# A change to a kernel

A Trainium2 kernel in raw Bass. Each change is traced through the code before it is run; then its result is given, and at the end why.

## The inputs

The reference program's inputs, by name, type and shape:

~~~text
x: float32 [32, 128, 256]
ctx_1024: float32 [32, 128, 256]
g_xattn: float32 [1]
g_ffn: float32 [1]
L0_xattn_Wi: float32 [256, 256]
L0_xattn_bi: float32 [256]
L0_xattn_Wg: float32 [256, 256]
L0_xattn_bg: float32 [256]
L0_xattn_A: float32 [256, 256]
L0_xattn_Bm: float32 [256, 256]
L0_xattn_Wo: float32 [256, 256]
L0_xattn_bo: float32 [256]
L0_xattn_decay: float32 [1, 16, 1]
L0_ffn_w_shared_in: float32 [256, 512]
L0_ffn_w_shared_out: float32 [256, 256]
L0_ffn_w1_shared: float32 [256, 512]
L0_ffn_w2: float32 [8, 256, 256]
L0_ffn_w_gate: float32 [256, 8]
L0_ffn_gate_bias: float32 [8]
~~~

## The kernel

This version passes the check below. Parts that the changes do not touch are left out, as marked.

~~~python
from contextlib import ExitStack
import concourse.bass as bass
from concourse import mybir
F32 = mybir.dt.float32
F32R = mybir.dt.float32r
F16 = mybir.dt.float16
ALU = mybir.AluOpType
ACT = mybir.ActivationFunctionType
AX_X = mybir.AxisListType.X
P = 128
B, S, D = 32, 128, 256
KC = D // P
BLOCKS = P // 32
HEADS = 16
E = 8
STEPS = 8
HALVES = 2
J = STEPS // HALVES
TOK = STEPS * B
TILES = S // STEPS
EPS = 1e-5
WARMUP = 6
PSCALE = 256.0
def gated_layer(nc, x, ctx_in, g_xattn, g_ffn, Wi, bi, Wg, bg, A, Bm, Wo, bo, decay,
                w_shared_in, w_shared_out, w1_shared, w2, w_gate, gate_bias, out):
    with ExitStack() as stack:
        def sb(name, shape, dt=F32):
            return stack.enter_context(nc.sbuf_tensor(name, shape, dt))
        def two(name, shape, dt=F32):
            return [sb(f"{name}{n}", shape, dt) for n in range(2)]
        def one(name, shape, dt=F32):
            return [sb(name, shape, dt)] * 2
        def sem(name):
            return stack.enter_context(nc.semaphore(name))
# ... lines 35 to 42 left out
        BmT = sb("BmT", [P, KC, D])
        split = {}
        for n in ("inp", "gate", "bm", "a", "wo", "so"):
            split[n] = (sb(f"{n}_hi", [P, KC, D], F32R), sb(f"{n}_lo", [P, KC, D], F32R))
        for n in ("sh", "w1"):
            split[n] = (sb(f"{n}_hi", [P, KC, 2 * D], F32R), sb(f"{n}_lo", [P, KC, 2 * D], F32R))
        split["w2"] = (sb("w2_hi", [P, KC, E, D], F32R), sb("w2_lo", [P, KC, E, D], F32R))
        wgate_s = sb("wgate_s", [P, KC, BLOCKS, 32], F32R)
        raw_w2 = [raw_sq[n] for n in ("Wi", "Wg", "Bm", "A")] + [WgT, BmT, sb("raw_w2", [P, KC, D]), raw_sq["Wo"]]
        a16 = (sb("a16_hi", [P, KC, D], F16), sb("a16_lo", [P, KC, D], F16))
        bm_bias = sb("bm_bias", [P, KC, TOK])
        ident = sb("ident", [P, P])
# ... lines 55 to 128 left out
        rec = [stack.enter_context(nc.psum_tensor(f"rec{n}", [P, KC, TOK], F32)) for n in range(2)]
        bank = [stack.enter_context(nc.psum_tensor(f"bank{n}", [P, 512], F32)) for n in range(6)]
# ... lines 131 to 137 left out
        setup_pe = sem("setup_pe")
        setup_dve = sem("setup_dve")
        setup_act = sem("setup_act")
        wide_hi = sem("wide_hi")
        wide_lo = sem("wide_lo")
# ... lines 143 to 149 left out
        gt_ready, inp_ready, cn_ready, cn_hi, cn_lo = (sem(n) for n in ("gt_ready", "inp_ready", "cn_ready", "cn_hi_ready", "cn_lo_ready"))
        bias_in = sem("bias_in")
        bm_done = sem("bm_done")
        ac_done = sem("ac_done")
# ... lines 154 to 178 left out
        BIASES = 16 * 2
        SMALL = 16 * 4
        B_TX, B_WO, B_SO, B_INP, B_GATE, B_T2, B_LG = 1, 4, 0, 2, 3, 0, 3
        B_SHA, B_SHB, B_W1A, B_W1B = 0, 1, 4, 5
        B_PAIR = [4, 1, 2, 4, 5, 3, 5, 1]
        def halves(ap):
            return ap.rearrange("p (s b j) -> p s b j", s=HALVES, b=B)
        def by_time(ap):
            return ap.rearrange("p b (j s) -> p s b j", s=HALVES)
        def step_of(t3, t):
            return t3[:, :, :].rearrange("p c (s b j) -> p c s b j", s=HALVES, b=B)[:, :, t % HALVES, :, t // HALVES]
        def flat(t3):
            return t3.rearrange("p a b -> p (a b)")
        class Static:
            static = True
            def n(self, m):
                return m + 1
            def steps(self, m, t):
                return STEPS * m + t
            def dma(self, m):
                return 16 * (m // 2 + 1)
            def pairs(self, m, n):
                return E * m + n + 1
            def context(self, m):
                return 16 * BLOCKS * (m // 2 + 1)
            def has(self, m):
                return 0 <= m < TILES
            def tile(self, m):
                return m
        class Looped:
            static = False
            def __init__(self, eng, reg):
                self.eng, self.reg, self.known = eng, reg, {}
            def kept(self, key, value):
                if key not in self.known:
                    self.known[key] = self.eng.snap(value)
                return self.known[key]
            def n(self, m):
                return self.kept(("n", m), self.reg * 2 + (m + 1))
            def steps(self, m, t):
                return self.kept(("steps", m, t), self.reg * (2 * STEPS) + (STEPS * m + t))
            def dma(self, m):
                return self.kept(("dma", m // 2), self.reg * 16 + 16 * (m // 2 + 1))
            def pairs(self, m, n):
                return self.kept(("pairs", m, n), self.reg * (2 * E) + (E * m + n + 1))
            def context(self, m):
                return self.kept(("context", m // 2), self.reg * (16 * BLOCKS) + 16 * BLOCKS * (m // 2 + 1))
            def has(self, m):
                return True
            def tile(self, m):
                return self.reg * 2 + m
        FIRST_FULL, LAST_FULL = 3, TILES - 4
        TAIL = range(LAST_FULL + 1, TILES + 3)
        def run(eng, iteration):
            for i in range(1, FIRST_FULL):
                iteration(i, Static())
            with eng.Fori(FIRST_FULL // 2, LAST_FULL // 2) as reg:
                k = Looped(eng, reg)
                iteration(1, k)
                iteration(2, k)
            for i in TAIL:
                iteration(i, Static())
        first = Static()
        block = stack.enter_context(nc.Block())
        @block.sync
        def _(sp):
            def part(t2):
                return t2[:, :].rearrange("(b j) e -> b j e", j=J)
            def load_x(m, k):
                sp.dma_start(x_sb[m % 2][:, :], x_tiles[k.tile(m)]).then_inc(x_in[m % 2], 16)
            def load_xr(i, k):
                sp.dma_start(xr_sb[i % 2][:, :], x_tiles[k.tile(i)]).then_inc(xr_in[i % 2], 16)
            def load_c(m, k):
                for i in range(BLOCKS):
                    sp.dma_start(c_sb[m % 2][32 * i:32 * (i + 1), :, :], c_tiles[k.tile(m), i]).then_inc(c_in[m % 2], 16)
            def square(n, w):
                sp.dma_start(raw_sq[n][:, :, :], w.rearrange("(k p) i -> p k i", p=P)).then_inc(load[n], 16)
# ... lines 256 to 285 left out
            def iteration(i, k):
# ... lines 287 to 298 left out
                if k.has(i - 3):
                    sp.wait_ge(pair_used[E - 1], k.n(i - 3))
                    sp.dma_start(o_tiles[k.tile(i - 3)], acc[(i - 3) % 2][:, :, :].rearrange("p s d -> p (s d)")).then_inc(out_done[(i - 3) % 2], 16)
# ... lines 302 to 305 left out
        def _(pe):
            def transposed(dst, src):
                for kr in range(KC):
                    for kc in range(KC):
                        last = pe.transpose(dst[:, kc * D + kr * P:kc * D + (kr + 1) * P],
                                            src[:, kr, kc * P:(kc + 1) * P], ident[:, :])
                return last
            def composed(dst, right):
                for kc in range(KC):
                    for mk in range(KC):
                        last = pe.matmul(dst[:, kc * D:(kc + 1) * D], raw_sq["Wi"][:, mk, kc * P:(kc + 1) * P],
                                         right[:, mk, :], start=(kc == 0 and mk == 0), stop=(mk == KC - 1),
                                         skip_group_check=True)
                return last
            def feature_product(dst, n, acts, start, col=0, done=None):
                w_hi, w_lo = split[n]
                a_hi, a_lo = acts
                first = start
# ... lines 324 to 332 left out
            def token_product(dst, w, acts, s, start):
                a_hi, a_lo = acts
                first = start
                for kc in range(KC):
                    for a, part in ((a_hi, 0), (a_hi, 1), (a_lo, 0)):
                        last = pe.matmul(dst, a[:, kc, s * P:(s + 1) * P], w(part, kc), start=first,
                                         stop=(kc == KC - 1 and a is a_lo), skip_group_check=True)
                        first = False
                return last
            def recurrence(i, t, k):
                if not k.has(i):
                    return
                o = step_of(rec[i % 2], t)
                pe.wait_ge(uh_ready[t], k.n(i))
                for oc in range(KC):
                    for kc in range(KC):
                        for w in a16:
                            pe.matmul(o[:, oc, :], w[:, kc, oc * P:(oc + 1) * P], u_hi[t % 2][:, kc, :],
                                      start=False, stop=False, skip_group_check=True)
                pe.wait_ge(ul_ready[t], k.n(i))
                for oc in range(KC):
                    for kc in range(KC):
                        last = pe.matmul(o[:, oc, :], a16[0][:, kc, oc * P:(oc + 1) * P], u_lo[t % 2][:, kc, :],
                                         start=False, stop=(kc == KC - 1), skip_group_check=True)
                last.then_inc(sum_done[t], 1)
            def pair(n, m, k):
                q, s = n // 2, n % 2
                if k.static and m == 0:
                    pe.wait_ge(w2_lo, 2 * q + 2)
                last = token_product(bank[B_PAIR[n]][:, :],
                                     lambda part, kc: split["w2"][part][:, kc, 2 * q:2 * q + 2, :].rearrange("p e c -> p (e c)"),
                                     hid_s[m % 2], s, True)
                last.then_inc(pair_done[n], 1)
            def kept_warm(n):
                for _ in range(n):
                    pe.matmul(bank[5][:, 0:P], ident[:, :], ident[:, :], start=True, stop=True)
            def x_transposed(a, k):
                if not k.has(a):
                    return
                if k.has(a - 3):
                    pe.wait_ge(hs_ready, k.n(a - 3))
                pe.wait_ge(xn1_ready, k.n(a))
                for s in range(HALVES):
                    for kc in range(KC):
                        last = pe.transpose(bank[B_TX][:, kc * TOK + s * P:kc * TOK + (s + 1) * P],
                                            xn1[a % 2][:, s, kc * P:(kc + 1) * P], ident[:, :])
                last.then_inc(tx_done, 1)
            def x1_transposed(c, k):
                if not k.has(c):
                    return
                if k.has(c - 1):
                    pe.wait_ge(acc_ready, k.n(c - 1))
                pe.wait_ge(xn2_ready, k.n(c))
                for s in range(HALVES):
                    for kc in range(KC):
                        last = pe.transpose(bank[B_T2][:, kc * TOK + s * P:kc * TOK + (s + 1) * P],
                                            xn2[c % 2][:, s, kc * P:(kc + 1) * P], ident[:, :])
                last.then_inc(t2_done, 1)
            def inp_product(a, k):
                if not k.has(a):
                    return
                if k.has(a - 4):
                    pe.wait_ge(pair_used[2], k.n(a - 4))
                pe.wait_ge(ret_hi, k.n(a))
                pe.wait_ge(ret_lo, k.n(a))
                feature_product(bank[B_INP], "inp", ret_s[a % 2], True).then_inc(inp_done, 1)
            def gate_product(a, k):
                if not k.has(a):
                    return
                if k.has(a - 4):
                    pe.wait_ge(pair_used[5], k.n(a - 4))
                feature_product(bank[B_GATE], "gate", ret_s[a % 2], True).then_inc(gate_done, 1)
            def addend_bm(a, k):
                if not k.has(a):
                    return
                pe.wait_ge(bias_in, k.n(a))
                rec_flat = flat(rec[a % 2][:, :, :])
                feature_product(rec_flat, "bm", ret_s[a % 2], False).then_inc(bm_done, 1)
            def addend_a(a, k):
                if not k.has(a):
                    return
                pe.wait_ge(cn_hi, k.n(a))
                pe.wait_ge(cn_lo, k.n(a))
                feature_product(flat(rec[a % 2][:, :, :]), "a", cn_s[a % 2], False).then_inc(ac_done, 1)
            pe.wait_ge(consts, 1)
            for n in range(WARMUP):
                at = slice((n * P) % (KC * TOK), (n * P) % (KC * TOK) + P)
                pe.matmul(flat(rec[0][:, :, :])[:, at], ident[:, :], ident[:, :], start=(n == 0),
                          stop=(n == WARMUP - 1), skip_group_check=True)
            pe.wait_ge(load["Wi"], 16)
            transposed(bank[3], raw_sq["Wi"]).then_inc(setup_pe, 1)
            pe.wait_ge(load["Wg"], 16)
            transposed(bank[4], raw_sq["Wg"]).then_inc(setup_pe, 1)
            pe.wait_ge(load["Bm"], 16)
            transposed(bank[5], raw_sq["Bm"]).then_inc(setup_pe, 1)
            x_transposed(0, first)
            pe.wait_ge(setup_act, 3)
            composed(flat(rec[1][:, :, :]), WgT).then_inc(setup_pe, 1)
            pe.wait_ge(setup_dve, 2)
            inp_product(0, first)
            pe.wait_ge(load["biases"], BIASES)
            pe.wait_ge(setup_act, 4)
            for n, m in enumerate((WgT, BmT)):
                for oc in range(KC):
                    for mk in range(KC):
                        last = pe.matmul(bank[4][:, n * KC + oc:n * KC + oc + 1], m[:, mk, oc * P:(oc + 1) * P],
                                         cols[:, mk:mk + 1], start=(n == 0 and oc == 0 and mk == 0),
                                         stop=(mk == KC - 1), skip_group_check=True)
            last.then_inc(setup_pe, 1)
            pe.wait_ge(setup_dve, 3)
            gate_product(0, first)
            pe.wait_ge(load["A"], 16)
            transposed(bank[5], raw_sq["A"]).then_inc(setup_pe, 1)
            composed(flat(rec[1][:, :, :]), BmT).then_inc(setup_pe, 1)
            x_transposed(1, first)
            pe.wait_ge(load["Wo"], 16)
            pe.wait_ge(setup_dve, 6)
            transposed(bank[4], raw_sq["Wo"]).then_inc(setup_pe, 1)
            pe.wait_ge(setup_dve, 8)
            addend_bm(0, first)
            addend_a(0, first)
            pe.wait_ge(setup_dve, 9)
            recurrence(0, 0, first)
            inp_product(1, first)
            recurrence(0, 1, first)
            gate_product(1, first)
            recurrence(0, 2, first)
            recurrence(0, 3, first)
            addend_bm(1, first)
            recurrence(0, 4, first)
            x_transposed(2, first)
            recurrence(0, 5, first)
            addend_a(1, first)
            recurrence(0, 6, first)
            recurrence(0, 7, first)
            inp_product(2, first)
            def iteration(i, k):
                a, c, d, e = i + 1, i - 1, i - 2, i - 3
                ahead = k.static and i == 1
                recurrence(i, 0, k)
                if ahead:
                    gate_product(a, k)
                else:
                    x_transposed(a, k)
                if k.has(e):
                    if k.has(d):
                        pe.wait_ge(lg_ready, k.n(d))
                    else:
                        pe.wait_ge(pair_used[5], k.n(e - 1))
                    pair(5, e, k)
                recurrence(i, 1, k)
                if k.has(c):
                    if k.has(d):
                        pe.wait_ge(sil_w_ready, k.n(d))
                    pe.wait_ge(st_hi, k.n(c))
                    pe.wait_ge(st_lo, k.n(c))
                    for s in range(HALVES):
                        last = token_product(bank[B_WO][:, s * D:(s + 1) * D],
                                             lambda part, kc: split["wo"][part][:, kc, :], st_s[c % 2], s, s == 0)
                    last.then_inc(wo_done, 1)
                if k.has(e):
                    if k.has(d):
                        pe.wait_ge(hid_ready, k.n(d))
                    else:
                        pe.wait_ge(pair_used[4], k.n(e))
                    pair(6, e, k)
                recurrence(i, 2, k)
                if ahead:
                    addend_bm(a, k)
                if k.has(d):
                    if k.static and d == 0:
                        pe.wait_ge(so_split, 1)
                    pe.wait_ge(hs_hi, k.n(d))
                    pe.wait_ge(hs_lo, k.n(d))
                    for s in range(HALVES):
                        last = token_product(bank[B_SO][:, s * D:(s + 1) * D],
                                             lambda part, kc: split["so"][part][:, kc, :], hs_s, s, s == 0)
                    last.then_inc(so_done, 1)
                if k.has(e):
                    if k.has(a):
                        pe.wait_ge(ret_ready, k.n(a))
                    if not k.has(d):
                        pe.wait_ge(pair_used[1], k.n(e))
                    pair(7, e, k)
                recurrence(i, 3, k)
                if ahead:
                    kept_warm(3)
                if k.has(d):
                    if k.has(c):
                        pe.wait_ge(x1_ready, k.n(c))
                    pe.wait_ge(hid_hi, k.n(d))
                    pe.wait_ge(hid_lo, k.n(d))
                    pair(0, d, k)
                if not ahead:
                    inp_product(a, k)
                    gate_product(a, k)
                recurrence(i, 4, k)
                if ahead:
                    addend_a(a, k)
                else:
                    addend_bm(a, k)
                if k.has(d):
                    if k.has(e):
                        pe.wait_ge(pair_used[7], k.n(e))
                    pair(1, d, k)
                if not ahead:
                    x1_transposed(c, k)
                recurrence(i, 5, k)
                if ahead:
                    kept_warm(2)
                    x1_transposed(c, k)
# ... lines 544 to 577 left out
                if not ahead:
                    addend_a(a, k)
                if k.has(c):
                    if k.has(d):
# ... lines 582 to 592 left out
        def _(act):
            def tanh_step(i, t, k):
                if k.has(i):
                    if t == 0 and k.has(i - 2):
                        act.wait_ge(st_lo, k.n(i - 2))
                    act.wait_ge(sum_done[t], k.n(i))
                    act.activation(step_of(state[i % 2], t), step_of(rec[i % 2], t), ACT.Tanh,
                                   scale=1.0 / PSCALE).then_inc(st_ready[t], 1)
            def context_squares(a, k):
                if not k.has(a):
                    return
                act.wait_ge(turned, k.n(a))
                if k.has(a - 1):
                    act.wait_ge(r_ready, k.n(a - 1))
                    act.copy(c2[a % 2][:, :, :, 0], r[(a - 1) % 2][:, :, :, STEPS])
                for kc in range(KC):
                    last = act.activation(c2[a % 2][:, kc, :, 1:STEPS + 1],
                                          c_turned[:, :, :].rearrange("p (t k) b -> p k b t", k=KC)[:, kc], ACT.Square)
                last.then_inc(c2_ready, 1)
            def bias_set(a, k):
                if not k.has(a):
                    return
                if k.static and a == 0:
                    act.wait_ge(setup_dve, 6)
                if k.static and a == 1:
                    act.wait_ge(setup_dve, 8)
                if k.has(a - 2):
                    act.wait_ge(st_ready[STEPS - 1], k.n(a - 2))
                act.copy(flat(rec[a % 2][:, :, :]), flat(bm_bias[:, :, :])).then_inc(bias_in, 1)
            def ret_high(a, k):
                if not k.has(a):
                    return
                act.wait_ge(ret_ready, k.n(a))
                if k.has(a - 1):
                    act.wait_ge(bm_done, k.n(a - 1))
                act.copy(flat(ret_s[a % 2][0][:, :, :]), flat(ret[a % 2][:, :, :])).then_inc(ret_hi, 1)
            def inp_biased(a, k):
                if not k.has(a):
                    return
                act.wait_ge(inp_done, k.n(a))
                if k.has(a - 1):
                    act.wait_ge(cn_ready, k.n(a - 1))
                for kc in range(KC):
                    last = act.activation(inp[a % 2][:, kc, :], bank[B_INP][:, kc * TOK:(kc + 1) * TOK],
                                          ACT.Identity, bias=cols[:, kc:kc + 1])
                last.then_inc(inp_ready, 1)
            def gate_tanh(a, k):
                if not k.has(a):
                    return
                act.wait_ge(gate_done, k.n(a))
                if k.has(a - 2):
                    act.wait_ge(uh_ready[STEPS - 1], k.n(a - 2))
                for kc in range(KC):
                    last = act.activation(gt[a % 2][:, kc, :], bank[B_GATE][:, kc * TOK:(kc + 1) * TOK],
                                          ACT.Tanh, bias=half_gate_bias[:, kc:kc + 1], scale=0.5)
                last.then_inc(gt_ready, 1)
            def cn_high(a, k):
                if not k.has(a):
                    return
                act.wait_ge(cn_ready, k.n(a))
                if k.has(a - 1):
                    act.wait_ge(ac_done, k.n(a - 1))
                act.copy(flat(cn_s[a % 2][0][:, :, :]), flat(cn[a % 2][:, :, :])).then_inc(cn_hi, 1)
            def x_normalised(f, k):
                if not k.has(f):
                    return
                act.wait_ge(ln1_shift, k.n(f))
                if k.has(f - 1):
                    act.wait_ge(tx_done, k.n(f - 1))
                for s in range(HALVES):
                    last = act.activation(xn1[f % 2][:, s, :], x_sb[f % 2][:, s * D:(s + 1) * D], ACT.Identity,
                                          bias=nr1[f % 2][:, s:s + 1], scale=rs1[f % 2][:, s:s + 1])
                last.then_inc(xn1_ready, 1)
            def x1_normalised(c, k):
                if not k.has(c):
                    return
                act.wait_ge(ln2_shift, k.n(c))
                if k.has(c - 1):
                    act.wait_ge(t2_done, k.n(c - 1))
                for s in range(HALVES):
                    last = act.activation(xn2[c % 2][:, s, :], x1[c % 2][:, s, :], ACT.Identity,
                                          bias=nr2[c % 2][:, s:s + 1], scale=rs2[c % 2][:, s:s + 1])
                last.then_inc(xn2_ready, 1)
            def w2_high(e):
                act.wait_ge(load["w2"], 16 * E)
                act.copy(split["w2"][0][:, :, e, :], raw_w2[e][:, :, :]).then_inc(ffn2_hi, 1)
            act.wait_ge(consts, 1)
            act.activation(tgf[:, :], minus_half[:, 0:1], ACT.Silu).then_inc(setup_act, 1)
            x_normalised(0, first)
            context_squares(0, first)
            act.wait_ge(setup_pe, 1)
            act.copy(flat(split["inp"][0][:, :, :]), bank[3][:, :]).then_inc(setup_act, 1)
            act.wait_ge(setup_pe, 2)
            act.copy(flat(WgT[:, :, :]), bank[4][:, :]).then_inc(setup_act, 1)
            act.wait_ge(setup_pe, 3)
            act.mul(flat(BmT[:, :, :]), bank[5][:, :], PSCALE).then_inc(setup_act, 1)
            ret_high(0, first)
            act.wait_ge(setup_pe, 4)
            act.copy(flat(split["gate"][0][:, :, :]), flat(rec[1][:, :, :])).then_inc(setup_act, 1)
            x_normalised(1, first)
            act.wait_ge(load["biases"], BIASES)
            inp_biased(0, first)
            bias_set(0, first)
            act.wait_ge(setup_dve, 5)
            gate_tanh(0, first)
            act.wait_ge(setup_pe, 6)
            act.mul(flat(split["a"][0][:, :, :]), bank[5][:, :], -0.5 * PSCALE).then_inc(setup_act, 1)
            act.mul(flat(a16[0][:, :, :]), bank[5][:, :], 0.5 * PSCALE).then_inc(setup_act, 1)
            cn_high(0, first)
            act.wait_ge(setup_pe, 7)
            act.copy(flat(split["bm"][0][:, :, :]), flat(rec[1][:, :, :])).then_inc(setup_act, 1)
            context_squares(1, first)
            bias_set(1, first)
            ret_high(1, first)
            act.wait_ge(load["small"], SMALL)
            act.activation(tgx[:, :], gx[:, :], ACT.Tanh)
            act.wait_ge(setup_act, 1)
            act.activation(tgf[:, :], gf[:, :], ACT.Tanh).then_inc(setup_act, 1)
            tanh_step(0, 0, first)
            act.wait_ge(load["sh"], 16)
            act.copy(flat(split["sh"][0][:, :, :]), flat(raw_wide["sh"][:, :, :])).then_inc(wide_hi, 1)
            tanh_step(0, 1, first)
            inp_biased(1, first)
            tanh_step(0, 2, first)
            gate_tanh(1, first)
            tanh_step(0, 3, first)
            cn_high(1, first)
            x_normalised(2, first)
            tanh_step(0, 4, first)
            context_squares(2, first)
            act.wait_ge(load["wgate"], 16)
            act.wait_ge(setup_dve, 1)
            act.copy(wgate_s[:, :, :, 0:E], raw_wgate[:, :, :].unsqueeze(2).to_broadcast([P, KC, BLOCKS, E])).then_inc(wide_hi, 1)
            tanh_step(0, 5, first)
            act.wait_ge(load["w1"], 16)
            act.copy(flat(split["w1"][0][:, :, :]), flat(raw_wide["w1"][:, :, :])).then_inc(wide_hi, 1)
            tanh_step(0, 6, first)
            ret_high(2, first)
            act.wait_ge(setup_pe, 8)
            act.wait_ge(setup_act, 9)
            act.mul(flat(split["wo"][0][:, :, :]), bank[4][:, :], tgx[:, 0:1]).then_inc(setup_act, 1)
            tanh_step(0, 7, first)
            act.wait_ge(load["so"], 16)
            act.mul(flat(split["so"][0][:, :, :]), flat(raw_sq["so"][:, :, :]), tgf[:, 0:1]).then_inc(ffn2_hi, 1)
            w2_high(0)
            def iteration(i, k):
                a, c, d, f = i + 1, i - 1, i - 2, i + 2
                ahead = k.static and i == 1
                if k.has(c):
                    if k.has(c - 1):
                        act.wait_ge(wo_done, k.n(c - 1))
                    act.wait_ge(st_ready[STEPS - 1], k.n(c))
                    act.copy(flat(st_s[c % 2][0][:, :, :]), flat(state[c % 2][:, :, :])).then_inc(st_hi, 1)
                tanh_step(i, 0, k)
                if ahead:
                    inp_biased(a, k)
                if k.has(d):
                    act.wait_ge(w1_done, k.n(d))
                    if k.has(i - 3):
                        act.wait_ge(hid_ready, k.n(i - 3))
                    act.activation(flat(sil_w[:, :, :]), bank[B_W1A][:, :], ACT.Silu).then_inc(sil_w_ready, 1)
                    if k.has(i - 3):
                        act.wait_ge(so_done, k.n(i - 3))
                    act.wait_ge(hs_ready, k.n(d))
                    act.copy(flat(hs_s[0][:, :, :]), flat(hs[:, :, :])).then_inc(hs_hi, 1)
                tanh_step(i, 1, k)
                if ahead:
                    gate_tanh(a, k)
                else:
                    context_squares(a, k)
                bias_set(a, k)
                if k.has(d):
                    act.wait_ge(hid_ready, k.n(d))
                    if k.has(d - 2):
                        act.wait_ge(pair_done[E - 1], k.n(d - 2))
                    act.copy(flat(hid_s[d % 2][0][:, :, :]), flat(hid[:, :, :])).then_inc(hid_hi, 1)
                if ahead:
                    w2_high(1)
                tanh_step(i, 2, k)
                if ahead:
                    cn_high(a, k)
                if not ahead:
                    ret_high(a, k)
                if k.has(d):
                    act.wait_ge(ld_ready, k.n(d))
                    if k.has(d - 1):
                        act.wait_ge(numden, k.n(d - 1))
                    act.activation(flat(lt[:, :, :]), flat(ld[:, :, :]), ACT.Tanh, scale=0.5).then_inc(lt_ready, 1)
                if ahead:
                    w2_high(2)
                tanh_step(i, 3, k)
                if not ahead:
                    x1_normalised(c, k)
                if ahead:
                    w2_high(3)
                tanh_step(i, 4, k)
                if ahead:
                    x1_normalised(c, k)
                if not ahead:
                    inp_biased(a, k)
                    gate_tanh(a, k)
                if ahead:
                    w2_high(4)
# ... lines 796 to 819 left out
        def _(dve):
            def low(n, whole, hi, signal):
                dve.tensor_tensor(n, whole, hi.bitcast(F32), ALU.subtract).then_inc(signal, 1)
            def gated_state(i, t, k):
                if not k.has(i):
                    return
                m, t_next = (i, t + 1) if t + 1 < STEPS else (i + 1, 0)
                if not k.has(m):
                    return
                p = t_next % 2
                old, gate = step_of(state[i % 2], t), step_of(gt[m % 2], t_next)
                if t_next == 0:
                    dve.wait_ge(gt_ready, k.n(m))
                dve.wait_ge(st_ready[t], k.n(i))
                dve.scalar_tensor_tensor(out=u_hi[p][:, :, :], in0=gate, scalar=1.0, in1=old,
                                         op0=ALU.add, op1=ALU.mult).then_inc(uh_ready[t_next], 1)
                dve.scalar_tensor_tensor(out=u_full[p][:, :, :], in0=gate, scalar=1.0, in1=old,
                                         op0=ALU.add, op1=ALU.mult).then_inc(uf_ready, 1)
                dve.wait_ge(uf_ready, k.steps(m, t_next))
                dve.tensor_tensor(u_lo[p][:, :, :], u_full[p][:, :, :], u_hi[p][:, :, :],
                                  ALU.subtract).then_inc(ul_ready[t_next], 1)
# ... lines 841 to 854 left out
            def context_turned(a, k):
                if not k.has(a):
                    return
                if k.has(a - 1):
                    dve.wait_ge(c2_ready, k.n(a - 1))
                dve.wait_ge(c_in[a % 2], k.context(a))
                dve.transpose(flat(c_turned[:, :, :]), flat(c_sb[a % 2][:, :, :])).then_inc(turned, 1)
            def scanned(a, k):
                if not k.has(a):
                    return
                dve.wait_ge(c2_ready, k.n(a))
                dve.tensor_tensor_scan(r[a % 2][:, :, :, :].rearrange("p c b t -> p (c b t)"),
                                       dmask[:, :, :, :].rearrange("p c b t -> p (c b t)"),
                                       c2[a % 2][:, :, :, :].rearrange("p c b t -> p (c b t)"),
                                       0.0, ALU.mult, ALU.add).then_inc(r_ready, 1)
            def retained(a, k):
                if not k.has(a):
                    return
                dve.wait_ge(r_ready, k.n(a))
                dve.wait_ge(tx_done, k.n(a))
                if k.has(a - 1):
                    dve.wait_ge(ret_hi, k.n(a - 1))
                for kc in range(KC):
                    last = dve.tensor_tensor(halves(ret[a % 2][:, kc, :]), halves(bank[B_TX][:, kc * TOK:(kc + 1) * TOK]),
                                             by_time(r[a % 2][:, kc, :, 1:STEPS + 1]), ALU.mult)
                last.then_inc(ret_ready, 1)
            def ret_low(a, k):
                if not k.has(a):
                    return
                dve.wait_ge(ret_hi, k.n(a))
                dve.wait_ge(ret_ready, k.n(a))
                if k.has(a - 1):
                    dve.wait_ge(bm_done, k.n(a - 1))
                low(flat(ret_s[a % 2][1][:, :, :]), flat(ret[a % 2][:, :, :]), flat(ret_s[a % 2][0][:, :, :]), ret_lo)
            def blend(a, k):
                if not k.has(a):
                    return
                dve.wait_ge(inp_ready, k.n(a))
                dve.wait_ge(gt_ready, k.n(a))
                if k.has(a - 1):
                    dve.wait_ge(cn_hi, k.n(a - 1))
                    dve.wait_ge(cn_lo, k.n(a - 1))
                dve.scalar_tensor_tensor(out=flat(cn[a % 2][:, :, :]), in0=flat(gt[a % 2][:, :, :]), scalar=-1.0,
                                         in1=flat(inp[a % 2][:, :, :]), op0=ALU.add, op1=ALU.mult).then_inc(cn_ready, 1)
            def cn_low(a):
                dve.wait_ge(cn_hi, first.n(a))
                if a > 0:
                    dve.wait_ge(ac_done, first.n(a - 1))
                dve.wait_ge(cn_ready, first.n(a))
                low(flat(cn_s[a % 2][1][:, :, :]), flat(cn[a % 2][:, :, :]), flat(cn_s[a % 2][0][:, :, :]), cn_lo)
            def projected(c, k):
                if not k.has(c):
                    return
                dve.wait_ge(wo_done, k.n(c))
                dve.wait_ge(xr_ready, k.n(c))
                dve.tensor_tensor(x1[c % 2][:, :, :].rearrange("p s d -> p (s d)"), bank[B_WO][:, :],
                                  xr_sb[c % 2][:, :], ALU.add).then_inc(x1_ready, 1)
            def x_stats(f, k):
                if not k.has(f):
                    return
                dve.wait_ge(x_in[f % 2], k.dma(f))
                for s in range(HALVES):
                    last = dve.bn_stats(st1[f % 2][:, s, :], x_sb[f % 2][:, s * D:(s + 1) * D])
                last.then_inc(ln1_stats, 1)
            def x_aggregate(f, k):
                if not k.has(f):
                    return
                for s in range(HALVES):
                    last = dve.bn_aggr(mv1[f % 2][:, s, :], st1[f % 2][:, s, :])
                last.then_inc(ln1_aggr, 1)
            def x_variance(f, k):
                if not k.has(f):
                    return
                dve.wait_ge(ln1_aggr, k.n(f))
                dve.tensor_scalar(ve1[f % 2][:, :], mv1[f % 2][:, :, 1], EPS, None, ALU.add)
                dve.tensor_scalar(nm1[f % 2][:, :], mv1[f % 2][:, :, 0], -1.0, None, ALU.mult).then_inc(ln1_var, 1)
            def first_moments(f):
                x_stats(f, first)
                dve.wait_ge(ln1_stats, first.n(f))
                x_aggregate(f, first)
                x_variance(f, first)
            dve.memset(c2[0][:, :, :, 0], 0.0)
            dve.memset(wgate_s[:, :, :, :].bitcast(F32), 0.0)
            dve.memset(dmask[:, :, :, 0], 0.0)
            dve.memset(u_lo[0][:, :, :], 0.0).then_inc(ul_ready[0], 1)
            dve.memset(u_hi[0][:, :, :], 0.0).then_inc(uh_ready[0], 1)
            first_moments(0)
            context_turned(0, first)
            dve.wait_ge(load["decay"], 16 * KC)
            for kc in range(KC):
                last = dve.tensor_copy(dmask[:, kc, :, 1:STEPS + 1],
                                       dec_cols[:, kc:kc + 1].unsqueeze(2).to_broadcast([P, B, STEPS]))
            last.then_inc(setup_dve, 1)
            dve.wait_ge(setup_dve, 1)
            scanned(0, first)
            retained(0, first)
            dve.wait_ge(setup_act, 2)
            low(flat(split["inp"][1][:, :, :]), bank[3][:, :], flat(split["inp"][0][:, :, :]), setup_dve)
            ret_low(0, first)
            first_moments(1)
            dve.wait_ge(setup_act, 5)
            low(flat(split["gate"][1][:, :, :]), flat(rec[1][:, :, :]), flat(split["gate"][0][:, :, :]), setup_dve)
            dve.wait_ge(load["biases"], BIASES)
            dve.wait_ge(setup_pe, 5)
            dve.tensor_tensor(half_gate_bias[:, :], bank[4][:, 0:KC], cols[:, KC:2 * KC], ALU.add).then_inc(setup_dve, 1)
            dve.wait_ge(setup_dve, 4)
            dve.tensor_scalar(half_gate_bias[:, :], half_gate_bias[:, :], 0.5, None, ALU.mult).then_inc(setup_dve, 1)
            dve.tensor_copy(bm_bias[:, :, :], bank[4][:, KC:2 * KC].unsqueeze(2).to_broadcast([P, KC, TOK])).then_inc(setup_dve, 1)
            context_turned(1, first)
            blend(0, first)
            dve.wait_ge(setup_act, 7)
            dve.scalar_tensor_tensor(out=flat(split["a"][1][:, :, :]), in0=bank[5][:, :], scalar=-0.5 * PSCALE,
                                     in1=flat(split["a"][0][:, :, :]).bitcast(F32),
                                     op0=ALU.mult, op1=ALU.subtract).then_inc(setup_dve, 1)
            cn_low(0)
            dve.wait_ge(setup_act, 8)
            low(flat(split["bm"][1][:, :, :]), flat(rec[1][:, :, :]), flat(split["bm"][0][:, :, :]), setup_dve)
            dve.scalar_tensor_tensor(out=flat(a16[1][:, :, :]), in0=bank[5][:, :], scalar=0.5 * PSCALE,
                                     in1=flat(a16[0][:, :, :]), op0=ALU.mult, op1=ALU.subtract).then_inc(setup_dve, 1)
            scanned(1, first)
            retained(1, first)
            ret_low(1, first)
            gated_state(0, 0, first)
            dve.wait_ge(setup_act, 9)
            dve.tensor_scalar(tgbo[:, :], bo_all[:, :], tgx[:, 0:1], None, ALU.mult).then_inc(setup_dve, 1)
            for e in range(E):
                dve.memset(tri[:, e, e:E], 0.0)
                if e > 0:
                    last = dve.memset(tri[:, e, 0:e], 1.0)
            last.then_inc(setup_dve, 1)
            gated_state(0, 1, first)
            first_moments(2)
            gated_state(0, 2, first)
            context_turned(2, first)
            blend(1, first)
            gated_state(0, 3, first)
            cn_low(1)
            gated_state(0, 4, first)
            scanned(2, first)
            gated_state(0, 5, first)
            retained(2, first)
            gated_state(0, 6, first)
            ret_low(2, first)
            dve.wait_ge(setup_act, 10)
            dve.scalar_tensor_tensor(out=flat(split["wo"][1][:, :, :]), in0=bank[4][:, :], scalar=tgx[:, 0:1],
                                     in1=flat(split["wo"][0][:, :, :]).bitcast(F32),
                                     op0=ALU.mult, op1=ALU.subtract).then_inc(setup_dve, 1)
            gated_state(0, 7, first)
            dve.wait_ge(ffn2_hi, 1)
            dve.scalar_tensor_tensor(out=flat(split["so"][1][:, :, :]), in0=flat(raw_sq["so"][:, :, :]), scalar=tgf[:, 0:1],
                                     in1=flat(split["so"][0][:, :, :]).bitcast(F32),
                                     op0=ALU.mult, op1=ALU.subtract).then_inc(so_split, 1)
            def iteration(i, k):
                a, c, d, e, f = i + 1, i - 1, i - 2, i - 3, i + 2
                ahead = k.static and i == 1
                sparse = k.static and i <= 2
                early = k.static and i == 2
                gated_state(i, 0, k)
                if k.has(d):
                    dve.wait_ge(sil_w_ready, k.n(d))
                    if k.has(d - 1):
                        dve.wait_ge(hid_hi, k.n(d - 1))
                        dve.wait_ge(hid_lo, k.n(d - 1))
                    dve.tensor_tensor(flat(hid[:, :, :]), bank[B_W1B][:, :], flat(sil_w[:, :, :]),
                                      ALU.mult).then_inc(hid_ready, 1)
                if not ahead:
                    context_turned(a, k)
                gated_state(i, 1, k)
                if ahead:
                    blend(a, k)
                if not ahead:
                    scanned(a, k)
                if not ahead:
                    retained(a, k)
                if early:
                    gated_state(i, 2, k)
                    projected(c, k)
                if k.has(d):
                    dve.wait_ge(lg_ready, k.n(d))
                    dve.tensor_reduce(lmax[:, :], lg[:, :, :], AX_X, ALU.max).then_inc(lmax_ready, 1)
                if k.has(d):
                    if k.has(d - 1):
                        dve.wait_ge(beat_ready, k.n(d - 1))
                    mine = lg[:, :, :].unsqueeze(3).to_broadcast([P, HALVES, E, E])
                    others = lg[:, :, :].unsqueeze(2).to_broadcast([P, HALVES, E, E])
                    dve.tensor_tensor(more[:, :, :, :], others, mine, ALU.is_gt)
                    dve.tensor_tensor(same[:, :, :, :], others, mine, ALU.is_equal).then_inc(same_ready, 1)
                add_pair(5, e, k)
                if k.has(d):
                    dve.wait_ge(lmax_ready, k.n(d))
                    dve.tensor_tensor(ld[:, :, :], lg[:, :, :], lmax[:, :].unsqueeze(2).to_broadcast([P, HALVES, E]),
                                      ALU.subtract).then_inc(ld_ready, 1)
                if not early:
                    gated_state(i, 2, k)
                if not early:
                    projected(c, k)
                if not ahead:
                    ret_low(a, k)
                if k.has(c):
                    dve.wait_ge(x1_ready, k.n(c))
                    for s in range(HALVES):
                        last = dve.bn_stats(st2[c % 2][:, s, :], x1[c % 2][:, s, :])
                    last.then_inc(ln2_stats, 1)
                    if sparse:
                        gated_state(i, 3, k)
                    dve.wait_ge(ln2_stats, k.n(c))
                if k.has(d):
                    dve.wait_ge(lt_ready, k.n(d))
                    dve.tensor_scalar(num[:, :, :], lt[:, :, :], 1.0, None, ALU.add)
                    dve.tensor_scalar(den[:, :, :], lt[:, :, :], -1.0, 1.0, ALU.mult, ALU.add).then_inc(numden, 1)
                if k.has(c):
# ... lines 1066 to 1113 left out
                if k.has(c):
                    dve.wait_ge(xn2_hi, k.n(c))
                    if k.has(c - 1):
                        dve.wait_ge(w1_done, k.n(c - 1))
                    low(flat(xn2_s[c % 2][1][:, :, :]), bank[B_T2][:, :], flat(xn2_s[c % 2][0][:, :, :]), xn2_lo)
                x_variance(f, k)
                add_pair(1, d, k)
# ... lines 1121 to 1145 left out
        def _(pool):
# ... lines 1147 to 1149 left out
            pool.affine_select(out=ident[:, :], in_=ident[:, :], compare_op=ALU.not_equal, fill=1.0, base=0,
                               pattern=[[-1, P]], channel_multiplier=1).then_inc(consts, 1)
            def low(n, whole, hi, signal):
                pool.tensor_tensor(n, whole, hi.bitcast(F32), ALU.subtract).then_inc(signal, 1)
            def x_rstd(f, k):
                if not k.has(f):
                    return
                pool.wait_ge(ln1_var, k.n(f))
                pool.tensor_tensor(rs1[f % 2][:, :], ve1[f % 2][:, :], minus_half[:, :], ALU.pow).then_inc(ln1_rstd, 1)
                pool.wait_ge(ln1_rstd, k.n(f))
                pool.tensor_tensor(nr1[f % 2][:, :], nm1[f % 2][:, :], rs1[f % 2][:, :], ALU.mult).then_inc(ln1_shift, 1)
            def residual(i, k):
                if not k.has(i):
                    return
                pool.wait_ge(xr_in[i % 2], k.dma(i))
                for s in range(HALVES):
                    last = pool.tensor_tensor(xr_sb[i % 2][:, s * D:(s + 1) * D], xr_sb[i % 2][:, s * D:(s + 1) * D],
                                              tgbo[:, :], ALU.add)
                last.then_inc(xr_ready, 1)
            def w2_low(e):
                pool.wait_ge(ffn2_hi, e + 2)
                low(split["w2"][1][:, :, e, :], raw_w2[e][:, :, :], split["w2"][0][:, :, e, :], w2_lo)
            with nc.allow_non_contiguous_dma(reason="small vectors"):
                for kc in range(KC):
# ... lines 1174 to 1180 left out
            pool.wait_ge(wide_hi, 1)
            low(flat(split["sh"][1][:, :, :]), flat(raw_wide["sh"][:, :, :]), flat(split["sh"][0][:, :, :]), wide_lo)
            x_rstd(2, first)
            pool.wait_ge(wide_hi, 2)
            low(wgate_s[:, :, :, E:2 * E], raw_wgate[:, :, :].unsqueeze(2).to_broadcast([P, KC, BLOCKS, E]),
                wgate_s[:, :, :, 0:E], wide_lo)
            pool.wait_ge(setup_dve, 10)
            residual(0, first)
            pool.wait_ge(wide_hi, 3)
            low(flat(split["w1"][1][:, :, :]), flat(raw_wide["w1"][:, :, :]), flat(split["w1"][0][:, :, :]), wide_lo)
            def cn_low(a, k):
                if not k.has(a):
                    return
                pool.wait_ge(cn_hi, k.n(a))
                if k.has(a - 1):
                    pool.wait_ge(ac_done, k.n(a - 1))
                low(flat(cn_s[a % 2][1][:, :, :]), flat(cn[a % 2][:, :, :]), flat(cn_s[a % 2][0][:, :, :]), cn_lo)
            def iteration(i, k):
                a, c, d, f = i + 1, i - 1, i - 2, i + 2
                ahead = k.static and i == 1
                if k.has(c):
                    pool.wait_ge(st_hi, k.n(c))
                    if k.has(c - 1):
                        pool.wait_ge(wo_done, k.n(c - 1))
                    low(flat(st_s[c % 2][1][:, :, :]), flat(state[c % 2][:, :, :]), flat(st_s[c % 2][0][:, :, :]), st_lo)
                if k.has(d):
                    pool.wait_ge(hs_hi, k.n(d))
                    if k.has(d - 1):
                        pool.wait_ge(so_done, k.n(d - 1))
                    low(flat(hs_s[1][:, :, :]), flat(hs[:, :, :]), flat(hs_s[0][:, :, :]), hs_lo)
                    pool.wait_ge(hid_hi, k.n(d))
                    if k.has(d - 2):
                        pool.wait_ge(pair_done[E - 1], k.n(d - 2))
                    low(flat(hid_s[d % 2][1][:, :, :]), flat(hid[:, :, :]), flat(hid_s[d % 2][0][:, :, :]), hid_lo)
                if k.has(d):
                    if k.static and d == 0:
                        pool.wait_ge(setup_dve, 11)
                    pool.wait_ge(same_ready, k.n(d))
                    pool.tensor_tensor(same_l[:, :, :, :].rearrange("p s e f -> p s (e f)"),
# ... lines 1220 to 1256 left out
_INS = ["x", "ctx_1024", "g_xattn", "g_ffn", "L0_xattn_Wi", "L0_xattn_bi", "L0_xattn_Wg", "L0_xattn_bg", "L0_xattn_A",
        "L0_xattn_Bm", "L0_xattn_Wo", "L0_xattn_bo", "L0_xattn_decay", "L0_ffn_w_shared_in", "L0_ffn_w_shared_out",
        "L0_ffn_w1_shared", "L0_ffn_w2", "L0_ffn_w_gate", "L0_ffn_gate_bias"]
_OUTS = [((B, S, D), "float32")]
def kernel(**inputs):
# ... lines 1262 to 1267 left out
    for name in _INS:
        a = _np.ascontiguousarray(inputs[name])
        arrays[f"in_{name}_dram"] = a
        args.append(nc.dram_tensor(f"in_{name}_dram", a.shape, _mybir.dt.from_np(a.dtype), kind="ExternalInput").ap())
    for i, (shape, dtype) in enumerate(_OUTS):
        dt = _mybir.dt.from_np(_np.dtype(dtype))
        args.append(nc.dram_tensor(f"out_{i}_dram", shape, dt, kind="ExternalOutput").ap())
# ... lines 1275 to 1278 left out
~~~

## The check

Each version is built for the chip and then run in the instruction-level simulator with its race detector on. The run must end, and the outputs must be finite and agree with the reference within bounds. A version can fail by a data race, a semaphore race, a deadlock, NaN or inf, wrong values, a read of memory that it has not written, or a refusal by the build. The simulator fills memory that was never written with NaN and refuses most reads of bytes that still belong to an earlier tile.

## Change 1, to the kernel above

~~~diff
--- before.py
+++ after.py
@@ -448,9 +448,11 @@
             pe.wait_ge(load["Wo"], 16)
             pe.wait_ge(setup_dve, 6)
             transposed(bank[4], raw_sq["Wo"]).then_inc(setup_pe, 1)
+            pe.wait_ge(bias_in, 1)
+            pe.wait_ge(setup_dve, 7)
+            addend_a(0, first)
             pe.wait_ge(setup_dve, 8)
             addend_bm(0, first)
-            addend_a(0, first)
             pe.wait_ge(setup_dve, 9)
             recurrence(0, 0, first)
             inp_product(1, first)
@@ -697,11 +699,11 @@
             gate_tanh(0, first)
             act.wait_ge(setup_pe, 6)
             act.mul(flat(split["a"][0][:, :, :]), bank[5][:, :], -0.5 * PSCALE).then_inc(setup_act, 1)
-            act.mul(flat(a16[0][:, :, :]), bank[5][:, :], 0.5 * PSCALE).then_inc(setup_act, 1)
             cn_high(0, first)
             act.wait_ge(setup_pe, 7)
             act.copy(flat(split["bm"][0][:, :, :]), flat(rec[1][:, :, :])).then_inc(setup_act, 1)
             context_squares(1, first)
+            act.mul(flat(a16[0][:, :, :]), bank[5][:, :], 0.5 * PSCALE).then_inc(setup_act, 1)
             bias_set(1, first)
             ret_high(1, first)
             act.wait_ge(load["small"], SMALL)
@@ -962,17 +964,18 @@
             dve.tensor_copy(bm_bias[:, :, :], bank[4][:, KC:2 * KC].unsqueeze(2).to_broadcast([P, KC, TOK])).then_inc(setup_dve, 1)
             context_turned(1, first)
             blend(0, first)
-            dve.wait_ge(setup_act, 7)
+            dve.wait_ge(setup_act, 6)
             dve.scalar_tensor_tensor(out=flat(split["a"][1][:, :, :]), in0=bank[5][:, :], scalar=-0.5 * PSCALE,
                                      in1=flat(split["a"][0][:, :, :]).bitcast(F32),
                                      op0=ALU.mult, op1=ALU.subtract).then_inc(setup_dve, 1)
             cn_low(0)
+            dve.wait_ge(setup_act, 7)
+            low(flat(split["bm"][1][:, :, :]), flat(rec[1][:, :, :]), flat(split["bm"][0][:, :, :]), setup_dve)
+            scanned(1, first)
+            retained(1, first)
             dve.wait_ge(setup_act, 8)
-            low(flat(split["bm"][1][:, :, :]), flat(rec[1][:, :, :]), flat(split["bm"][0][:, :, :]), setup_dve)
             dve.scalar_tensor_tensor(out=flat(a16[1][:, :, :]), in0=bank[5][:, :], scalar=0.5 * PSCALE,
                                      in1=flat(a16[0][:, :, :]), op0=ALU.mult, op1=ALU.subtract).then_inc(setup_dve, 1)
-            scanned(1, first)
-            retained(1, first)
             ret_low(1, first)
             gated_state(0, 0, first)
             dve.wait_ge(setup_act, 9)
~~~

### Trace

1. The hunks.
 - PE setup: `addend_a(0, first)` moves ahead of `addend_bm(0, first)`, behind new waits `bias_in` 1 and `setup_dve` 7. It touches rec[0], cn_s[0], split["a"].
 - ACT setup: the `a16[0]` mul, which reads bank[5], moves from before `cn_high(0)` to after `context_squares(1)`.
 - DVE setup: the wait before the "a" low part drops from `setup_act` 7 to 6. "bm" low now waits 7. `scanned(1)` and `retained(1)` move ahead of the `a16[1]` op, which waits 8.

2. Renumbered counts. ACT increments `setup_act` as: Silu 1, inp 2, WgT 3, BmT 4, gate 5, a hi 6, bm hi 7, a16[0] 8, tgf Tanh 9, wo 10. Formerly a16[0] was 7 and bm hi 8. DVE keeps its order: dmask 1, inp 2, gate 3, add 4, mult 5, bm_bias 6, a lo 7, bm lo 8, a16[1] 9, tgbo 10, tri 11. Waits 6, 7 and 8 on DVE therefore name a hi, bm hi and a16[0], the data each next op reads. Each of these two semaphores, `setup_act` and `setup_dve`, has one incrementing engine, and the Trainium skill's PSUM page calls the ACT and DVE queues strict FIFO.

3. Does PE read "a" operands early? `setup_dve` 7 follows a lo, itself behind a hi at `setup_act` 6; `addend_a` waits `cn_hi` and `cn_lo`. The rec[0] seed from `bias_set(0)` is covered by the new `pe.wait_ge(bias_in, 1)`. All operands are present.

4. Does accumulation survive the swap? WARMUP runs n=0..5 over columns 0,128,256,384,0,128 with start only at n=0, so all 512 columns of rec[0] have their bits set. `bias_set(0)` then overwrites the data, and both addends pass start False. The sum only changes order. The middle of `feature_product` is left out.

5. Is there a cycle? PE waits `setup_dve` 7, which needs a hi (`setup_pe` 6, already issued by PE) and `blend(0)`. `cn_low(0)` needs `cn_high(0)`, which needs `blend(0)`. bm hi needs `setup_pe` 7, sent before Wo. `scanned(1)` needs c2 from `context_squares(1)`, which needs `turned` 2 and `r_ready` 1, both earlier on DVE. a16[0] follows without a DVE wait. `bias_set(1)` waits `setup_dve` 8, and bm lo precedes `scanned(1)`. `ret_high(1)` needs `bm_done` 1 and `ret_ready` 2; neither depends on ACT beyond that point. No cycle appears.

6. rec[1]: `bias_set(1)` overwrites it after `setup_dve` 8, so bm lo has read it. The first recurrence waits `setup_dve` 9, behind a16[1], which is behind `setup_act` 8. a16 is complete in time.

7. bank[5] has four readers: ACT a hi, DVE a lo, ACT a16[0], DVE a16[1]. Formerly DVE waited 7, so both ACT reads had completed before a lo began. Now a lo starts at 6. Can ACT's a16[0] read run beside it? ACT's waits between the two reads are `cn_ready` 1 (from `blend(0)`, issued before a lo), `setup_pe` 7, `turned` 2 and `r_ready` 1. None follows a lo. `setup_pe` 7 comes from `composed(..., BmT)`, which PE issues without waiting `setup_dve` 7. ACT's first wait that covers a lo is in `bias_set(1)`, after the mul.

8. Both are reads, so do they matter? bank[5] is [P, 512] fp32, exactly one 2 KiB bank, and both ops cover all partitions. The skill's PSUM page says two engines on one bank and quadrant collide, ScalarE read against VectorE read included, with wrong data read. The old wait on 7 exceeded what a lo's data needed, and it provided exactly this separation.

9. Another bank[5] pair is a16[0] against a16[1], closed by `dve.wait_ge(setup_act, 8)`. While DVE reads rec[1] for bm lo, ACT reads bank[5], a different bank. `retained(1)` reads bank 1, written by `x_transposed(1)` and guarded by `tx_done`. PE's next visible write to bank[5], `kept_warm`, comes after the recurrence.

10. Weighing: operands, counts and liveness hold. The one fault is the unordered ACT and DVE pair on bank[5]. If the detector judges by ordering, it is reported whatever the timing; if only by overlap in time, the intervening ACT work may hide it. The forecast is a PSUM bank conflict between a16[0]'s read and a lo's read.

Verdict before the run: it fails with a data race (chance of passing: 30 in 100).

### Result

The version failed with a data race.

~~~text
PsumBankConflict: PSUM bank conflict (core 0): Activation READ(bank5) and the earlier DVE READ(bank5) both use PSUM bank 7, partitions 0-31, and nothing orders them: the earlier instruction is DVE instruction #32 and engine Activation is only synchronized with DVE instructions through #31.
Prior Instruction I-3548 : DVE TensorScalarPtr wait:S[setup_act]>=6 out=[dt.float32r@a_lo_set:[[512, 128], [1, 512]]] in=[dt.float32@bank5_set:[[512, 128], [1, 512]], -128, dt.float32@a_hi_set:[[512, 128], [1, 512]]] op0=AluOpType.mult reverse0=False op1=AluOpType.subtract reverse1=False apply_transpose=False is_tensor_scalar_addr=False is_scalar_tensor_tensor=True is_tensor_tensor_scan=False negate_second_output=False  update:S[setup_dve]++1
Current Instruction I-2944 : ACT Activation out=[dt.float16@a16_hi_set:[[512, 128], [1, 512]]] in=[dt.float32@bank5_set:[[512, 128], [1, 512]], 0, 128, 0] func=ActivationFunctionType.Identity  update:S[setup_act]++1
~~~

## Trying a fix

Steps 7 and 8 found it: Activation I-2944 is the `a16[0]` mul, and DVE #32, I-3548, is the a lo op waiting `setup_act` 6. Activation knows DVE only through #31. The mul must wait for `setup_dve` 7; delaying a lo instead would undo its earlier start.

~~~diff
--- before.py
+++ after.py
@@ -704,4 +704,5 @@
             act.copy(flat(split["bm"][0][:, :, :]), flat(rec[1][:, :, :])).then_inc(setup_act, 1)
             context_squares(1, first)
+            act.wait_ge(setup_dve, 7)
             act.mul(flat(a16[0][:, :, :]), bank[5][:, :], 0.5 * PSCALE).then_inc(setup_act, 1)
             bias_set(1, first)
~~~

The a lo op raises `setup_dve` to 7 on completion, so the mul's read of bank[5] follows it; `a16[1]` still waits `setup_act` 8. The a lo op needs `setup_act` 6 and `blend(0)`, both fed by earlier ACT work, so the new wait should close no cycle. No semaphore count changes. The remaining risk is a second conflict hidden by this one, perhaps around the moved `addend_a(0)` or `retained(1)`; none appears in the printed lines. Chance of passing: 90 in 100.

The patched version passed the check.

The pass confirms that ordering the mul behind `setup_dve` 7 removes the conflict and closes no cycle; the patched version was not run on a chip. The patch cures the fault. It gives up the a lo read beside the mul, an overlap that bank[5] cannot allow, and keeps every hunk of the change. Placing the mul after `bias_set(1, first)`, which waits `setup_dve` 8, looks like another place to mend; no run tested it.

## Why change 1 failed

The deciding rule: two engines that access one PSUM bank in the same 32-partition quadrant must be ordered, reads included. The check applies it by ordering, and the Trainium skill's PSUM page gives the reason. Before the change the mul came directly after a-high, and DVE's wait on `setup_act` 7 kept both ACT reads ahead of its own. On a chip nothing keeps the unpatched reads apart; if they overlap, the page reports status 1004 and wrong data. Whether they would overlap was not run.

The trace in hindsight. The verdict and the forecast of a bank conflict were right. Steps 7 and 8 decided it, and both the failure and the pass of the patched version bear them out. The result settles step 10's doubt whether the detector goes by ordering or by overlap: the message says "nothing orders them".

Step 7's "bank[5] has four readers" holds only for the transpose of A. In the printed setup ACT also reads bank[5] earlier, in the BmT mul, which makes five reads. That read raises `setup_act` to 4, which DVE's wait on 6 already covers, and does not bear on the fault.

Step 4 rested partly on the left-out middle of `feature_product`. The patched version keeps the PE swap and the changed waits, so its pass is consistent with steps 3 to 6.

To carry over. When a change moves an engine's read of a PSUM bank or lowers a wait count, check that any two accesses to that bank and quadrant by different engines among TensorE, ScalarE and VectorE stay ordered, two reads included, even where the lower count still covers the data.
